# First full version: raw Bass macaron block (MoE FFN, RWKV-6 attention, MoE FFN), five hand-synchronised engines, two sequence halves overlapped

A Trainium2 kernel in raw Bass, reviewed for correctness before it was run.

## The reference

~~~python
import numpy as np
import jax
import jax.numpy as jnp
def _softmax(x, axis=-1):
    return jax.nn.softmax(x, axis=axis)
def _gelu(x):
    return jax.nn.gelu(x, approximate=True)
def _silu(x):
    return jax.nn.silu(x)
def _sigmoid(x):
    return jax.nn.sigmoid(x)
def _layernorm(x, axis=-1, eps=1e-05):
    m = jnp.mean(x, axis=axis, keepdims=True)
    v = jnp.var(x, axis=axis, keepdims=True)
    return (x - m) / jnp.sqrt(v + eps)
def _scatter_add(tgt, idx, src, axis=0):
    return tgt.at[idx].add(src)
def _segment_sum(src, seg, n):
    return jax.ops.segment_sum(src, seg, n)
kernel_name = 'mk_macaron_d1_jaxref_r8_d4d0e9'
def setup_inputs(seed: int=0):
    np.random.seed(seed)
    _w = jnp.asarray
    def _L0_attn_setup():
        import jax, jax.numpy as jnp
        import numpy as np
        EPS = 1e-05
        key = jax.random.key(seed)
        ks = jax.random.split(key, 16)
        B, T, D = (8, 256, 128)
        Hh, KD, VD, LR, GLR = (4, 64, 128, 32, 64)
        s = 0.02
        w = lambda k, shape: jax.random.normal(k, shape, jnp.float32) * s
        return {'hidden_states': jax.random.normal(ks[0], (B, T, D), jnp.float32), 'mu_x': w(ks[1], (D,)), 'W_x1': w(ks[2], (5 * LR, D)), 'W_x2': w(ks[3], (D, 5 * LR)), 'x_bias': jnp.zeros((5, D), jnp.float32), 'W_r': w(ks[4], (KD, D)), 'W_k': w(ks[5], (KD, D)), 'W_v': w(ks[6], (VD, D)), 'W_g': w(ks[7], (VD, D)), 'A_w': w(ks[8], (GLR, D)), 'B_w': w(ks[9], (KD, GLR)), 'b_w': jnp.zeros((KD,), jnp.float32), 'bonus': w(ks[10], (Hh, KD // Hh)), 'gn_weight': jnp.ones((VD,), jnp.float32), 'gn_bias': jnp.zeros((VD,), jnp.float32), 'W_o': w(ks[11], (D, VD))}
    _L0_attn_in = _L0_attn_setup()
    def _L0_ffn_setup():
        import jax, jax.numpy as jnp
        import numpy as np
        B, N, C, F, E, K = (2, 256, 128, 512, 8, 2)
        key = jax.random.key(seed)
        k = jax.random.split(key, 6)
        xavier1 = float(np.sqrt(6.0 / (C + F)))
        xavier2 = float(np.sqrt(6.0 / (F + C)))
        return {'x': jax.random.normal(k[0], (B, N, C), dtype=jnp.float32), 'router_w': jax.random.normal(k[1], (E, C), dtype=jnp.float32) * 0.01, 'w1': jax.random.uniform(k[2], (E, F, C), dtype=jnp.float32, minval=-xavier1, maxval=xavier1), 'b1': jnp.zeros((E, F), dtype=jnp.float32), 'w2': jax.random.uniform(k[3], (E, C, F), dtype=jnp.float32, minval=-xavier2, maxval=xavier2), 'b2': jnp.zeros((E, C), dtype=jnp.float32)}
    _L0_ffn_in = _L0_ffn_setup()
    _d = {'L0_attn_hidden_states': _L0_attn_in['hidden_states'], 'L0_attn_mu_x': _L0_attn_in['mu_x'], 'L0_attn_W_x1': _L0_attn_in['W_x1'], 'L0_attn_W_x2': _L0_attn_in['W_x2'], 'L0_attn_x_bias': _L0_attn_in['x_bias'], 'L0_attn_W_r': _L0_attn_in['W_r'], 'L0_attn_W_k': _L0_attn_in['W_k'], 'L0_attn_W_v': _L0_attn_in['W_v'], 'L0_attn_W_g': _L0_attn_in['W_g'], 'L0_attn_A_w': _L0_attn_in['A_w'], 'L0_attn_B_w': _L0_attn_in['B_w'], 'L0_attn_b_w': _L0_attn_in['b_w'], 'L0_attn_bonus': _L0_attn_in['bonus'], 'L0_attn_gn_weight': _L0_attn_in['gn_weight'], 'L0_attn_gn_bias': _L0_attn_in['gn_bias'], 'L0_attn_W_o': _L0_attn_in['W_o'], 'L0_ffn_router_w': _L0_ffn_in['router_w'], 'L0_ffn_w1': _L0_ffn_in['w1'], 'L0_ffn_b1': _L0_ffn_in['b1'], 'L0_ffn_w2': _L0_ffn_in['w2'], 'L0_ffn_b2': _L0_ffn_in['b2']}
    _x0 = _d['L0_attn_hidden_states']
    _d['L0_attn_hidden_states'] = jax.random.normal(jax.random.fold_in(jax.random.key(seed), 1), (2, 1024, 128), dtype=_x0.dtype)
    del _x0
    return _d
def reference(L0_attn_hidden_states, L0_attn_mu_x, L0_attn_W_x1, L0_attn_W_x2, L0_attn_x_bias, L0_attn_W_r, L0_attn_W_k, L0_attn_W_v, L0_attn_W_g, L0_attn_A_w, L0_attn_B_w, L0_attn_b_w, L0_attn_bonus, L0_attn_gn_weight, L0_attn_gn_bias, L0_attn_W_o, L0_ffn_router_w, L0_ffn_w1, L0_ffn_b1, L0_ffn_w2, L0_ffn_b2):
    def _L0_attn_ref(hidden_states, mu_x, W_x1, W_x2, x_bias, W_r, W_k, W_v, W_g, A_w, B_w, b_w, bonus, gn_weight, gn_bias, W_o):
        import jax, jax.numpy as jnp
        import numpy as np
        EPS = 1e-05
        B, T, D = hidden_states.shape
        Hh = bonus.shape[0]
        x = hidden_states
        shifted = jnp.pad(x, ((0, 0), (1, 0), (0, 0)))[:, :T]
        delta = shifted - x
        lr = W_x1.shape[0] // 5
        z = jnp.tanh((x + delta * mu_x) @ W_x1.T).reshape(B, T, 5, lr)
        mus = jnp.einsum('blnr,dnr->blnd', z, W_x2.reshape(D, 5, lr)) + x_bias
        r_mu, w_mu, k_mu, v_mu, g_mu = (mus[:, :, i] for i in range(5))
        r = (x + delta * r_mu) @ W_r.T
        w = jnp.tanh((x + delta * w_mu) @ A_w.T) @ B_w.T + b_w
        k = (x + delta * k_mu) @ W_k.T
        v = (x + delta * v_mu) @ W_v.T
        g = (x + delta * g_mu) @ W_g.T
        K = W_r.shape[0] // Hh
        V = W_v.shape[0] // Hh
        r = r.reshape(B, T, Hh, K)
        k = k.reshape(B, T, Hh, K)
        w = -jnp.exp(w.reshape(B, T, Hh, K))
        v = v.reshape(B, T, Hh, V)
        u = bonus
        def step(S, inp):
            q_t, k_t, v_t, w_t = inp
            kv = k_t[..., :, None] * v_t[..., None, :]
            o_t = jnp.einsum('bhk,bhkv->bhv', q_t, S + u[None, :, :, None] * kv)
            S = jnp.exp(w_t)[..., None] * S + kv
            return (S, o_t)
        S0 = jnp.zeros((B, Hh, K, V), dtype=x.dtype)
        xs = (jnp.swapaxes(r, 0, 1), jnp.swapaxes(k, 0, 1), jnp.swapaxes(v, 0, 1), jnp.swapaxes(w, 0, 1))
        _, o = jax.lax.scan(step, S0, xs)
        o = jnp.swapaxes(o, 0, 1)
        mean = o.mean(-1, keepdims=True)
        var = o.var(-1, keepdims=True)
        o = (o - mean) / jnp.sqrt(var + EPS)
        o = o.reshape(B, T, Hh * V) * gn_weight + gn_bias
        o = o * jax.nn.silu(g)
        return o @ W_o.T
    def _L0_ffn_ref(x, router_w, w1, b1, w2, b2):
        import jax, jax.numpy as jnp
        import numpy as np
        B, N, C, F, E, K = (2, 256, 128, 512, 8, 2)
        Bb, Nn, Cc = x.shape
        x_flat = x.reshape(-1, Cc)
        logits = jnp.einsum('tc,ec->te', x_flat, router_w)
        probs = jax.nn.softmax(logits, axis=-1)
        top_w, top_idx = jax.lax.top_k(probs, K)
        top_w = top_w / (jnp.sum(top_w, axis=-1, keepdims=True) + 1e-09)
        h = jnp.einsum('tc,efc->tef', x_flat, w1) + b1[None]
        h = jax.nn.relu(h)
        y = jnp.einsum('tef,ecf->tec', h, w2) + b2[None]
        sel = jnp.take_along_axis(y, top_idx[:, :, None], axis=1)
        out = jnp.einsum('tkc,tk->tc', sel, top_w)
        return out.reshape(Bb, Nn, Cc)
    x = L0_attn_hidden_states
    x = x + 0.5 * _L0_ffn_ref(_layernorm(x, axis=-1), L0_ffn_router_w, L0_ffn_w1, L0_ffn_b1, L0_ffn_w2, L0_ffn_b2)
    x = x + _L0_attn_ref(_layernorm(x, axis=-1), L0_attn_mu_x, L0_attn_W_x1, L0_attn_W_x2, L0_attn_x_bias, L0_attn_W_r, L0_attn_W_k, L0_attn_W_v, L0_attn_W_g, L0_attn_A_w, L0_attn_B_w, L0_attn_b_w, L0_attn_bonus, L0_attn_gn_weight, L0_attn_gn_bias, L0_attn_W_o)
    x = x + 0.5 * _L0_ffn_ref(_layernorm(x, axis=-1), L0_ffn_router_w, L0_ffn_w1, L0_ffn_b1, L0_ffn_w2, L0_ffn_b2)
    return x
_drawn_inputs = setup_inputs
def setup_inputs(seed=0):
    import zlib
    import numpy as np
    out = dict(_drawn_inputs(seed))
    spreads = {'L0_attn_x_bias': (0.0, 0.379),
     'L0_attn_b_w': (0.0, 0.8),
     'L0_attn_gn_weight': (1.0, 0.6),
     'L0_attn_gn_bias': (0.0, 0.8),
     'L0_ffn_b1': (0.0, 0.1),
     'L0_ffn_b2': (0.0, 0.1)}
    factors = {'L0_attn_mu_x': 8.0,
     'L0_attn_W_x1': 8.0,
     'L0_attn_W_x2': 8.0,
     'L0_attn_A_w': 8.0,
     'L0_attn_B_w': 8.0,
     'L0_attn_bonus': 8.0}
    for name, (base, spread) in spreads.items():
        noise = np.random.default_rng([zlib.crc32(name.encode()), seed]).standard_normal(out[name].shape)
        drawn = base * np.exp(spread * noise) if base else spread * noise
        out[name] = jnp.asarray(drawn.astype(out[name].dtype))
    for name, factor in factors.items():
        out[name] = (out[name] * factor).astype(out[name].dtype)
    return out
~~~

## The kernel

A first version; none has passed the check yet.

The kernel runs both FFNs and the recurrent attention in one program, with tokens in two halves so that one half's attention overlaps the other half's expert FFN. Expert matmuls use fp32r operands split into a rounded part and a remainder, which keeps near-fp32 accuracy. The recurrence runs as 32 per-value `tensor_tensor_scan`s per half. Selection matmuls spread v over key partitions, and reduction matmuls collect q·S. SBUF regions and all eight PSUM banks are shared over phases, with every hand-over carried by counting semaphores.

~~~python
from contextlib import ExitStack
import concourse.bass as bass
from concourse import mybir
ALU = mybir.AluOpType
ACT = mybir.ActivationFunctionType
AX = mybir.AxisListType
F32 = mybir.dt.float32
F32R = mybir.dt.float32r
P = 128
NB = 2
NT = 512
E, FC = 8, 4
STEPS = NB * E
KD, NH, NV = 16, 4, 32
NG, VG = 2, 16
BH = NB * NH
EPS = 1e-5
STAGES = [(0, None), (1, 0), (0, 1), (1, None)]
LN_OF_FFN = [0, 2, 4, 5]
LN_OF_ATT = {0: 1, 1: 3}
H32, HS, TS, QS, SS = 4, 6, 4, 8, 4
C_ID, C_RED, C_CEN, C_AVG, C_BET, C_TIE = 0, 128, 256, 512, 640, 768
C_SEL = C_TIE + 64
C_ALL = C_SEL + VG * P
W_X1, W_X2, W_X2B, W_R, W_K, W_A, W_B = 0, 160, 288, 416, 480, 544, 608
W_V = 672
W_G = W_V + NG * NB * P
W_O = W_G + NG * NB * P
W_RT = W_O + NG * NB * P
W_B1, W_B2 = W_RT + E, W_RT + E + E * FC
W_MU, W_XB = W_B2 + E, W_B2 + E + 1
W_BW, W_U, W_GW, W_GB = W_XB + 5, W_XB + 6, W_XB + 7, W_XB + 7 + NG
W_ALL = W_GB + NG
def program(nc, xT_in, wexp_in, small_in, const_in, out):
    with ExitStack() as ctx:
        def sb(name, shape, dt=F32):
            return ctx.enter_context(nc.sbuf_tensor(name, shape, dt))
        def sem(name):
            return ctx.enter_context(nc.semaphore(name))
        xT = sb("xT", [P, 2, NB, NT])
        pool_a = sb("pool_a", [P, 10 * NT])
        wraw = pool_a[:, 0:4 * NT].rearrange("p (a n) -> p a n", a=2)
        sel_raw = pool_a[:, 4 * NT:8 * NT]
        u = pool_a[:, :].rearrange("p (i b n) -> p i b n", i=5, b=NB)
        kv = pool_a[:, 0:2 * NT].rearrange("p (a n) -> p a n", a=2)
        o = pool_a[:, 2 * NT:4 * NT].rearrange("p (g n) -> p g n", g=NG)
        S = pool_a[:, 4 * NT:4 * NT + SS * (NT + 1)].rearrange("p (a n) -> p a n", a=SS)
        whi = sb("whi", [P, E, 2, FC, P], F32R)
        wlo = sb("wlo", [P, E, 2, FC, P], F32R)
        small = sb("small", [P, W_ALL])
        const = sb("const", [P, C_SEL])
        sel = sb("sel", [P, VG, P], F32R)
        rwh = sb("rwh", [P, 2, E], F32R)
        mv = sb("mv", [P, 8, 2])
        bst = sb("bst", [P, 8, 6])
        std = sb("std", [P, 8])
        rstd = sb("rstd", [P, 8])
        epsc = sb("epsc", [P, 1])
        xnt = sb("xnt", [P, 8, P])
        aw = xnt[:, 0:4, :].rearrange("p a n -> p (a n)")
        quk = xnt[:, 4:8, :].rearrange("p a n -> p (a n)")
        xhi = sb("xhi", [P, NB, NT], F32R)
        xlo = sb("xlo", [P, NB, NT], F32R)
        rt = sb("rt", [P, 8, 8, E])
        rs = sb("rs", [P, 8, 8])
        gate = sb("gate", [P, 8, E])
        G = sb("G", [P, 2, NT])
        h32 = sb("h32", [P, H32, NT])
        hhi = sb("hhi", [P, HS, NT], F32R)
        hlo = sb("hlo", [P, HS, NT], F32R)
        gy = sb("gy", [P, 2, NT])
        xa = sb("xa", [P, NB, NT + 1])
        qs = sb("qs", [P, QS, NT])
        delta, xm, z0, z1 = qs[:, 0:2, :], qs[:, 2:4, :], qs[:, 4:6, :], qs[0:32, 6:8, :]
        mix = h32
        q = sb("q", [P, NT])
        kk = sb("kk", [P, NT])
        dec = sb("dec", [P, NT])
        vhi = sb("vhi", [P, NG, NT], F32R)
        vlo = sb("vlo", [P, NG, NT], F32R)
        sg = sb("sg", [P, NG, NT])
        carry = sb("carry", [P, NV])
        U = [ctx.enter_context(nc.psum_tensor(f"U{i}", [P, NT], F32)) for i in range(3)]
        Y = [ctx.enter_context(nc.psum_tensor(f"Y{i}", [P, NT], F32)) for i in range(2)]
        R = [ctx.enter_context(nc.psum_tensor(f"R{i}", [P, NT], F32)) for i in range(2)]
        OB = ctx.enter_context(nc.psum_tensor("OB", [P, NT], F32))
        MIXB = U + Y + R + [OB]
        ident = const[:, C_ID:C_ID + P]
        tie = const[:, C_TIE:C_TIE + 64].rearrange("p (t e) -> p t e", e=E)
        def w(at, n, rows=slice(0, P)):
            return small[rows, at:at + n]
        x_in, w_in, small_l, const_l, sel_l, out_done = sem("x_in"), [sem("w_in0"), sem("w_in1")], sem("small_in"), sem("const_in"), sem("sel_in"), sem("out_done")
        whi_s, wlo_s, setup = sem("w_hi"), sem("w_lo"), sem("setup")
        ln_src, ln_var, ln_std, ln_nrm, ln_T = (sem(n) for n in ("ln_src", "ln_var", "ln_std", "ln_nrm", "ln_T"))
        xn_hi, xn_lo, xa_rdy = sem("xn_hi"), sem("xn_lo"), sem("xa_rdy")
        lg, lg_sub, p_exp, gates = sem("logits"), sem("logits_sub"), sem("p_exp"), sem("gates")
        up, h_f, h_hi, h_lo = sem("up"), sem("h_f"), sem("h_hi"), sem("h_lo")
        g_T, g_c, down, comb, acc = sem("g_T"), sem("g_c"), sem("down"), sem("comb"), sem("acc")
        dch, pch, ach = sem("dve_chain"), sem("pool_chain"), sem("act_chain")
        xm_r, z_p, z_r, mus, mterm, u_r = sem("xm_r"), sem("z_p"), sem("z_r"), sem("mus"), sem("mterm"), sem("u_r")
        pr, aw_r, wb_r, att_in = sem("proj"), sem("aw_r"), sem("wb_r"), sem("att_in")
        sg_r, quk_r, bet, bv_r, vlo_r, bet_c, sel_r = sem("sg_r"), sem("quk_r"), sem("beta"), sem("bv_r"), sem("vlo_r"), sem("beta_c"), sem("sel_r")
        vb, kv_r, st_r, qs_r, red, o_r = sem("vb"), sem("kv_r"), sem("st_r"), sem("qs_r"), sem("red"), sem("o_r")
        seed, xa_prev, s_zero = sem("seed"), sem("xa_prev"), sem("s_zero")
        cen, sq_r, var_p, sd_r, yo_r, yp, x_att = sem("cen"), sem("sq_r"), sem("var_p"), sem("sd_r"), sem("yo_r"), sem("yp"), sem("x_att")
        block = ctx.enter_context(nc.Block())
        @block.sync
        def _(sp):
            xi = xT_in.rearrange("p (h b n) -> p h b n", h=2, b=NB)
            sp.dma_start(xT[:, 0, :, :], xi[:, 0]).then_inc(x_in, 16)
            sp.dma_start(const[:, :], const_in[:, 0:C_SEL]).then_inc(const_l, 16)
            for e in range(E):
                if e >= 2:
                    sp.wait_ge(whi_s, e - 1)
                    sp.wait_ge(wlo_s, e - 1)
                sp.dma_start(wraw[:, e % 2, :], wexp_in[:, e * 2 * NT:(e + 1) * 2 * NT]).then_inc(w_in[e % 2], 16)
                if e == 1:
                    sp.dma_start(small[:, :], small_in).then_inc(small_l, 16)
            sp.dma_start(sel_raw, const_in[:, C_SEL:C_ALL]).then_inc(sel_l, 16)
            sp.dma_start(xT[:, 1, :, :], xi[:, 1]).then_inc(x_in, 16)
            ov = out.rearrange("p (h b n) -> p h b n", h=2, b=NB)
            for s in (2, 3):
                for b in range(NB):
                    sp.wait_ge(acc, s * STEPS + (b + 1) * E)
                    sp.dma_start(ov[:, s - 2, b], xT[:, s - 2, b, :]).then_inc(out_done, 16)
            sp.wait_ge(out_done, 64)
        @block.tensor
        def _(pe):
            mm = pe.matmul
            def norm(L, half):
                for b in range(NB):
                    for t in range(4):
                        last = pe.transpose(U[b][:, t * P:(t + 1) * P], xT[:, half, b, t * P:(t + 1) * P], ident)
                last.then_inc(ln_src, 1)
                pe.wait_ge(ln_nrm, L + 1)
                for b in range(NB):
                    for t in range(4):
                        last = pe.transpose(R[b][:, t * P:(t + 1) * P], xnt[:, 4 * b + t, :], ident)
                last.then_inc(ln_T, 1)
            def router(s):
                pe.wait_ge(xn_hi, 2 * s + 2)
                pe.wait_ge(xn_lo, 2 * s + 2)
                for b in range(NB):
                    for t in range(4):
                        dst = OB[:, (4 * b + t) * E:(4 * b + t + 1) * E]
                        for n, (x, r) in enumerate(((xlo, 1), (xlo, 0), (xhi, 1), (xhi, 0))):
                            last = mm(dst, x[:, b, t * P:(t + 1) * P], rwh[:, r, :], start=(n == 0), stop=(n == 3))
                last.then_inc(lg, 1)
            def ffn_up(s, i, f):
                b, e = divmod(i, E)
                n = (s * STEPS + i) * FC + f
                if n >= 3:
                    pe.wait_ge(h_f, n - 2)
                dst = U[n % 3][:, :]
                mm(dst, wlo[:, e, 0, f, :], xhi[:, b, :], start=True, stop=False)
                mm(dst, whi[:, e, 0, f, :], xlo[:, b, :], start=False, stop=False)
                mm(dst, whi[:, e, 0, f, :], xhi[:, b, :], start=False, stop=True).then_inc(up, 1)
            def ffn_down(s, i, f):
                b, e = divmod(i, E)
                g = s * STEPS + i
                n = g * FC + f
                if f == 0 and g >= 2:
                    pe.wait_ge(comb, g - 1)
                pe.wait_ge(h_lo, n + 1)
                dst = Y[g % 2][:, :]
                mm(dst, wlo[:, e, 1, f, :], hhi[:, n % HS, :], start=(f == 0), stop=False)
                mm(dst, whi[:, e, 1, f, :], hlo[:, n % HS, :], start=False, stop=False)
                last = mm(dst, whi[:, e, 1, f, :], hhi[:, n % HS, :], start=False, stop=(f == FC - 1))
                last.then_inc(down, 1)
            def gates_out(s, i, bank):
                b, e = divmod(i, E)
                for t in range(4):
                    col = gate[:, 4 * b + t, e:e + 1].to_broadcast([P, P])
                    last = pe.transpose(R[bank][:, t * P:(t + 1) * P], col, ident)
                last.then_inc(g_T, 1)
            def v_spread(h, m, bank):
                g, j = order(m)
                mm(R[bank][:, :], sel[:, j, :], vlo[:, g, :], start=True, stop=False)
                mm(R[bank][:, :], sel[:, j, :], vhi[:, g, :], start=False, stop=True).then_inc(vb, 1)
            def reduce(h, n):
                pe.wait_ge(qs_r, h * NV + 4 * n + 4)
                if n % 4 == 0:
                    pe.wait_ge(o_r, h * NG + n // 4)
                c0 = C_RED + 32 * (n % 4)
                for c in range(4):
                    last = mm(OB[32 * c:32 * c + 32, :], const[:, c0:c0 + 32], qs[:, (4 * n + c) % QS, :],
                              start=(n % 4 == 0), stop=(n % 4 == 3))
                last.then_inc(red, 1)
            def attention_in(h):
                L = LN_OF_ATT[h]
                norm(L, h)
                pe.wait_ge(xm_r, h + 1)
                pe.wait_ge(xa_rdy, 2 * h + 2)
                for b in range(NB):
                    mm(U[b][:, :], w(W_X1, P), xm[:, b, :], start=True, stop=True)
                    mm(Y[b][0:32, :], w(W_X1 + P, 32), xm[:, b, :], start=True, stop=True).then_inc(z_p, 1)
                pe.wait_ge(z_r, 4 * h + 4)
                for n in range(5 * NB):
                    i, b = divmod(n, NB)
                    if n >= 8:
                        pe.wait_ge(mterm, 10 * h + n - 7)
                    lhsT = w(W_X2, P, slice(32 * i, 32 * i + 32)) if i < 4 else w(W_X2B, P, slice(0, 32))
                    rhs = z0[32 * i:32 * i + 32, b, :] if i < 4 else z1[:, b, :]
                    mm(MIXB[n % 8][:, :], lhsT, rhs, start=True, stop=True).then_inc(mus, 1)
                pe.wait_ge(mterm, 10 * h + 10)
                pe.wait_ge(u_r, 10 * h + 10)
                for b in range(NB):
                    hb = slice(64 * b, 64 * b + 64)
                    mm(U[2][hb, :], w(W_A, 64), u[:, 1, b, :], start=True, stop=True)
                    mm(U[0][hb, :], w(W_R, 64), u[:, 0, b, :], start=True, stop=True)
                    last = mm(U[1][hb, :], w(W_K, 64), u[:, 2, b, :], start=True, stop=True)
                last.then_inc(pr, 1)
                for g in range(NG):
                    for b in range(NB):
                        last = mm(Y[g][:, :], w(W_V + (g * NB + b) * P, P), u[:, 3, b, :], start=(b == 0), stop=(b == 1))
                    last.then_inc(pr, 1)
                for g in range(NG):
                    for b in range(NB):
                        last = mm(R[g][:, :], w(W_G + (g * NB + b) * P, P), u[:, 4, b, :], start=(b == 0), stop=(b == 1))
                    last.then_inc(pr, 1)
                pe.wait_ge(aw_r, h + 1)
                for b in range(NB):
                    hb = slice(64 * b, 64 * b + 64)
                    last = mm(OB[hb, :], w(W_B, 64, hb), aw[hb, :], start=True, stop=True)
                last.then_inc(wb_r, 1)
                pe.wait_ge(quk_r, h + 1)
                mm(U[2][:, :], const[:, C_BET:C_BET + P], quk[:, :], start=True, stop=True).then_inc(bet, 1)
            def attention_out(h):
                pe.wait_ge(o_r, NG * (h + 1))
                for g in range(NG):
                    for g2 in range(NG):
                        c0 = C_CEN if g == g2 else C_CEN + P
                        last = mm(U[g][:, :], const[:, c0:c0 + P], o[:, g2, :], start=(g2 == 0), stop=(g2 == 1))
                    last.then_inc(cen, 1)
                pe.wait_ge(sq_r, NG * (h + 1))
                for g in range(NG):
                    last = mm(U[2][:, :], const[:, C_AVG:C_AVG + P], xm[:, g, :], start=(g == 0), stop=(g == 1))
                last.then_inc(var_p, 1)
                pe.wait_ge(yo_r, NG * (h + 1))
                pe.wait_ge(comb, (h + 2) * STEPS)
                for b in range(NB):
                    for g in range(NG):
                        last = mm(Y[b][:, :], w(W_O + (g * NB + b) * P, P), o[:, g, :], start=(g == 0), stop=(g == 1))
                    last.then_inc(yp, 1)
            pe.wait_ge(const_l, 16)
            pe.wait_ge(x_in, 16)
            for s, (half, h) in enumerate(STAGES):
                if s == 1:
                    pe.wait_ge(x_in, 32)
                if h is not None:
                    if h == 0:
                        pe.wait_ge(small_l, 16)
                    pe.wait_ge(acc, s * STEPS)
                    pe.wait_ge(g_c, s * STEPS)
                    attention_in(h)
                    pe.wait_ge(bv_r, NG * (h + 1))
                    pe.wait_ge(att_in, h + 1)
                    pe.wait_ge(sel_r, 1)
                    pe.wait_ge(vlo_r, NG * (h + 1))
                    pe.wait_ge(sg_r, NG * (h + 1))
                if s >= 2:
                    pe.wait_ge(x_att, NB * (s - 1))
                    pe.wait_ge(g_c, s * STEPS)
                norm(LN_OF_FFN[s], half)
                router(s)
                nr = 0
                for i in range(STEPS + 1):
                    for f in range(FC):
                        if i < STEPS:
                            if s == 0:
                                pe.wait_ge(wlo_s, i % E + 1)
                                pe.wait_ge(whi_s, i % E + 1)
                            ffn_up(s, i, f)
                        if i > 0:
                            ffn_down(s, i - 1, f)
                    if i < STEPS:
                        g = s * STEPS + i
                        pe.wait_ge(gates, s + 1)
                        if h is None:
                            if i >= 2:
                                pe.wait_ge(g_c, g - 1)
                            gates_out(s, i, i % 2)
                        else:
                            if i >= 1:
                                pe.wait_ge(kv_r, h * NV + 2 * i - 1)
                            gates_out(s, i, i % 2)
                            if i >= 1:
                                pe.wait_ge(kv_r, h * NV + 2 * i)
                            v_spread(h, 2 * i, (i + 1) % 2)
                            pe.wait_ge(g_c, g + 1)
                            v_spread(h, 2 * i + 1, i % 2)
                            if i >= 3 and i % 2 == 1:
                                reduce(h, (i - 3) // 2)
                if h is not None:
                    reduce(h, 7)
                    attention_out(h)
        @block.scalar
        def _(act):
            def split_w(e):
                act.wait_ge(w_in[e % 2], 16 * (e // 2 + 1))
                act.activation(whi[:, e].rearrange("p a f n -> p (a f n)"), wraw[:, e % 2, :], ACT.Copy).then_inc(whi_s, 1)
            def norm_std(L):
                act.wait_ge(ln_var, L + 1)
                act.activation(std[:, :], mv[:, :, 1], ACT.Sqrt, bias=epsc[:, 0:1]).then_inc(ln_std, 1)
                act.wait_ge(ln_T, L + 1)
            def attention_in(h):
                norm_std(LN_OF_ATT[h])
                for b in range(NB):
                    act.activation(xa[:, b, 1:NT + 1], R[b][:, :], ACT.Copy).then_inc(xa_rdy, 1)
                for b in range(NB):
                    act.wait_ge(z_p, NB * h + b + 1)
                    act.activation(z0[:, b, :], U[b][:, :], ACT.Tanh).then_inc(z_r, 1)
                    act.activation(z1[:, b, :], Y[b][0:32, :], ACT.Tanh).then_inc(z_r, 1)
                act.wait_ge(pr, 5 * h + 1)
                act.activation(aw[:, :], U[2][:, :], ACT.Tanh).then_inc(aw_r, 1)
                act.activation(q[:, :], U[0][:, :], ACT.Copy).then_inc(ach, 1)
                act.activation(kk[:, :], U[1][:, :], ACT.Copy).then_inc(ach, 1)
                for g in range(NG):
                    act.wait_ge(pr, 5 * h + 2 + g)
                    act.activation(vhi[:, g, :], Y[g][:, :], ACT.Copy).then_inc(ach, 1)
                for g in range(NG):
                    act.wait_ge(pr, 5 * h + 4 + g)
                    act.activation(sg[:, g, :], R[g][:, :], ACT.Tanh, scale=0.5).then_inc(ach, 1)
                act.wait_ge(wb_r, h + 1)
                act.activation(dec[:, :], OB[:, :], ACT.Exp, bias=w(W_BW, 1)).then_inc(ach, 1)
                act.wait_ge(ach, 7 * (h + 1))
                act.activation(dec[:, :], dec[:, :], ACT.Exp, scale=-1.0).then_inc(att_in, 1)
                act.wait_ge(bet, h + 1)
                act.activation(aw[:, :], U[2][:, :], ACT.Copy).then_inc(bet_c, 1)
            def attention_out(h):
                for g in range(NG):
                    act.wait_ge(cen, NG * h + g + 1)
                    act.activation(xm[:, g, :], U[g][:, :], ACT.Square).then_inc(sq_r, 1)
                act.wait_ge(var_p, h + 1)
                act.activation(quk[:, :], U[2][:, :], ACT.Sqrt, bias=epsc[:, 0:1]).then_inc(sd_r, 1)
            act.wait_ge(setup, 1)
            split_w(0)
            split_w(1)
            for s, (half, h) in enumerate(STAGES):
                if h is not None:
                    attention_in(h)
                norm_std(LN_OF_FFN[s])
                for b in range(NB):
                    act.activation(xhi[:, b, :], R[b][:, :], ACT.Copy).then_inc(xn_hi, 1)
                act.wait_ge(lg_sub, s + 1)
                act.activation(rt[:, 1].rearrange("p t e -> p (t e)"), rt[:, 0].rearrange("p t e -> p (t e)"), ACT.Exp).then_inc(p_exp, 1)
                for i in range(STEPS):
                    g = s * STEPS + i
                    if s == 0 and i == 0:
                        act.wait_ge(small_l, 16)
                    for f in range(FC):
                        n = g * FC + f
                        e = i % E
                        act.wait_ge(up, n + 1)
                        if n >= H32:
                            act.wait_ge(h_lo, n - H32 + 1)
                        act.activation(h32[:, n % H32, :], U[n % 3][:, :], ACT.Relu,
                                       bias=w(W_B1 + e * FC + f, 1)).then_inc(h_f, 1)
                    act.wait_ge(g_T, g + 1)
                    if g >= 2:
                        act.wait_ge(comb, g - 1)
                    act.activation(G[:, g % 2, :], R[i % 2][:, :], ACT.Copy).then_inc(g_c, 1)
                    if s == 0 and i + 2 < E:
                        split_w(i + 2)
                if h is not None:
                    attention_out(h)
        @block.vector
        def _(dve):
            count = [0]
            def link(ins):
                count[0] += 1
                ins.then_inc(dch, 1)
                dve.wait_ge(dch, count[0])
            def split_w(e):
                dve.wait_ge(w_in[e % 2], 16 * (e // 2 + 1))
                dve.wait_ge(whi_s, e + 1)
                dve.tensor_tensor(wlo[:, e].rearrange("p a f n -> p (a f n)"), wraw[:, e % 2, :],
                                  whi[:, e].rearrange("p a f n -> p (a f n)"), ALU.subtract).then_inc(wlo_s, 1)
            def norm(L):
                dve.wait_ge(ln_src, L + 1)
                for t in range(8):
                    last = dve.bn_stats(bst[:, t, :], U[t // 4][:, t % 4 * P:(t % 4 + 1) * P])
                link(last)
                for t in range(8):
                    last = dve.bn_aggr(mv[:, t, :], bst[:, t, :])
                last.then_inc(ln_var, 1)
                dve.wait_ge(ln_std, L + 1)
                link(dve.reciprocal(rstd[:, :], std[:, :]))
                for t in range(8):
                    last = dve.tensor_scalar(xnt[:, t, :], U[t // 4][:, t % 4 * P:(t % 4 + 1) * P],
                                             mv[:, t, 0:1], rstd[:, t:t + 1], ALU.subtract, ALU.mult)
                last.then_inc(ln_nrm, 1)
            def bc(x):
                return x.rearrange("p (t a) -> p t a", a=1).to_broadcast([P, 8, E])
            def route(s):
                dve.wait_ge(lg, s + 1)
                L = OB[:, 0:8 * E].rearrange("p (t e) -> p t e", e=E)
                link(dve.tensor_reduce(rs[:, 0], L, AX.X, ALU.max))
                dve.tensor_tensor(rt[:, 0], L, bc(rs[:, 0]), ALU.subtract).then_inc(lg_sub, 1)
                dve.wait_ge(p_exp, s + 1)
                link(dve.tensor_reduce(rs[:, 1], rt[:, 1], AX.X, ALU.add))
                link(dve.reciprocal(rs[:, 2], rs[:, 1]))
                link(dve.tensor_tensor(rt[:, 2], rt[:, 1], bc(rs[:, 2]), ALU.mult))
                pp, ch = rt[:, 2], []
                for n in range(2):
                    m = rs[:, 3 + n]
                    link(dve.tensor_reduce(m, pp, AX.X, ALU.max))
                    link(dve.tensor_tensor(rt[:, 3], pp, bc(m), ALU.is_equal))
                    link(dve.tensor_tensor(rt[:, 3], rt[:, 3], tie, ALU.mult))
                    link(dve.tensor_reduce(rs[:, 5], rt[:, 3], AX.X, ALU.max))
                    link(dve.tensor_tensor(rt[:, 4 + n], tie, bc(rs[:, 5]), ALU.is_equal))
                    if n == 0:
                        link(dve.scalar_tensor_tensor(out=flat(rt[:, 6]), in0=flat(rt[:, 4]), scalar=-2.0, in1=flat(pp), op0=ALU.mult, op1=ALU.add))
                        pp = rt[:, 6]
                link(dve.tensor_tensor(rt[:, 7], rt[:, 4], rt[:, 5], ALU.add))
                link(dve.tensor_tensor(rt[:, 3], rt[:, 7], rt[:, 2], ALU.mult))
                link(dve.scalar_tensor_tensor(out=rs[:, 6], in0=rs[:, 3], scalar=1e-9, in1=rs[:, 4], op0=ALU.add, op1=ALU.add))
                link(dve.reciprocal(rs[:, 7], rs[:, 6]))
                link(dve.tensor_scalar(rs[:, 5], rs[:, 7], 0.5, None, ALU.mult))
                dve.tensor_tensor(gate[:, :, :], rt[:, 3], bc(rs[:, 5]), ALU.mult).then_inc(gates, 1)
            def flat(x):
                return x.rearrange("p t e -> p (t e)")
            def combine(s, i):
                g = s * STEPS + i
                dve.wait_ge(down, (g + 1) * FC)
                dve.wait_ge(g_c, g + 1)
                if g >= 2:
                    dve.wait_ge(acc, g - 1)
                dve.scalar_tensor_tensor(out=gy[:, g % 2, :], in0=Y[g % 2][:, :], scalar=w(W_B2 + i % E, 1),
                                         in1=G[:, g % 2, :], op0=ALU.add, op1=ALU.mult).then_inc(comb, 1)
            def attention_in(h):
                norm(LN_OF_ATT[h])
                dve.wait_ge(xa_rdy, 2 * h + 2)
                if h == 0:
                    link(dve.memset(xa[:, :, 0:1], 0.0))
                link(dve.tensor_tensor(delta[:, :, :], xa[:, :, 0:NT], xa[:, :, 1:NT + 1], ALU.subtract))
                dve.scalar_tensor_tensor(out=xm[:, :, :], in0=delta[:, :, :], scalar=w(W_MU, 1),
                                         in1=xa[:, :, 1:NT + 1], op0=ALU.mult, op1=ALU.add).then_inc(xm_r, 1)
                for n in range(10):
                    i, b = divmod(n, NB)
                    dve.wait_ge(mus, 10 * h + n + 1)
                    if n >= TS:
                        dve.wait_ge(u_r, 10 * h + n - TS + 1)
                    dve.scalar_tensor_tensor(out=mix[:, n % TS, :], in0=MIXB[n % 8][:, :], scalar=w(W_XB + i, 1),
                                             in1=delta[:, b, :], op0=ALU.add, op1=ALU.mult).then_inc(mterm, 1)
                dve.wait_ge(ach, 7 * h + 2)
                dve.scalar_tensor_tensor(out=quk[:, :], in0=q[:, :], scalar=w(W_U, 1), in1=kk[:, :],
                                         op0=ALU.mult, op1=ALU.mult).then_inc(quk_r, 1)
                for g in range(NG):
                    dve.wait_ge(ach, 7 * h + 3 + g)
                    dve.tensor_tensor(vlo[:, g, :], Y[g][:, :], vhi[:, g, :], ALU.subtract).then_inc(vlo_r, 1)
                for g in range(NG):
                    dve.wait_ge(ach, 7 * h + 5 + g)
                    dve.scalar_tensor_tensor(out=sg[:, g, :], in0=sg[:, g, :], scalar=1.0, in1=R[g][:, :],
                                             op0=ALU.add, op1=ALU.mult).then_inc(sg_r, 1)
                dve.wait_ge(bet_c, h + 1)
                for g in range(NG):
                    dve.tensor_tensor(o[:, g, :], Y[g][:, :], aw, ALU.mult).then_inc(bv_r, 1)
                if h == 0:
                    dve.memset(S[:, :, 0:1], 0.0).then_inc(s_zero, 1)
            def scan(h, m):
                n = h * NV + m
                dve.wait_ge(vb, n + 1)
                if n >= 2:
                    dve.wait_ge(st_r, n - 1)
                dve.tensor_tensor(kv[:, n % 2, :], R[v_bank(m)][:, :], kk[:, :], ALU.mult).then_inc(kv_r, 1)
                if n >= SS:
                    dve.wait_ge(qs_r, n - SS + 1)
                init = 0.0
                if h == 1:
                    dve.wait_ge(seed, m + 1)
                    init = carry[:, m:m + 1]
                dve.wait_ge(kv_r, n + 1)
                dve.tensor_tensor_scan(S[:, n % SS, 1:NT + 1], dec[:, :], kv[:, n % 2, :], init,
                                       ALU.mult, ALU.add).then_inc(st_r, 1)
            def take_o(h, g):
                dve.wait_ge(red, h * 8 + 4 * g + 4)
                dve.tensor_tensor(o[:, g, :], OB[:, :], o[:, g, :], ALU.add).then_inc(o_r, 1)
            def attention_out(h):
                dve.wait_ge(sd_r, h + 1)
                link(dve.reciprocal(aw[:, :], quk[:, :]))
                for g in range(NG):
                    link(dve.tensor_tensor(z0[:, g, :], U[g][:, :], aw[:, :], ALU.mult))
                    link(dve.tensor_scalar(z0[:, g, :], z0[:, g, :], w(W_GW + g, 1), w(W_GB + g, 1), ALU.mult, ALU.add))
                    dve.scalar_tensor_tensor(out=o[:, g, :], in0=z0[:, g, :], scalar=0.5, in1=sg[:, g, :],
                                             op0=ALU.mult, op1=ALU.mult).then_inc(yo_r, 1)
                for b in range(NB):
                    dve.wait_ge(yp, NB * h + b + 1)
                    dve.tensor_tensor(xT[:, h, b, :], Y[b][:, :], xT[:, h, b, :], ALU.add).then_inc(x_att, 1)
            dve.memset(epsc[:, :], EPS).then_inc(setup, 1)
            dve.wait_ge(const_l, 16)
            for s, (half, h) in enumerate(STAGES):
                if h is not None:
                    attention_in(h)
                if s == 0:
                    split_w(0)
                norm(LN_OF_FFN[s])
                if s == 0:
                    split_w(1)
                    dve.wait_ge(small_l, 16)
                    link(dve.tensor_copy(rwh[:, 0, :], w(W_RT, E)))
                    link(dve.tensor_tensor(rwh[:, 1, :], w(W_RT, E), rwh[:, 0, :], ALU.subtract))
                for b in range(NB):
                    dve.wait_ge(xn_hi, 2 * s + b + 1)
                    dve.tensor_tensor(xlo[:, b, :], R[b][:, :], xhi[:, b, :], ALU.subtract).then_inc(xn_lo, 1)
                route(s)
                for i in range(STEPS):
                    for f in range(FC):
                        n = (s * STEPS + i) * FC + f
                        dve.wait_ge(h_hi, n + 1)
                        if n >= HS:
                            dve.wait_ge(down, n - HS + 1)
                        dve.tensor_tensor(hlo[:, n % HS, :], h32[:, n % H32, :], hhi[:, n % HS, :], ALU.subtract).then_inc(h_lo, 1)
                    if s == 0 and i + 2 < E:
                        split_w(i + 2)
                    if s == 0 and i == E:
                        dve.wait_ge(sel_l, 16)
                        dve.tensor_copy(sel[:, :, :].rearrange("p j n -> p (j n)"), sel_raw).then_inc(sel_r, 1)
                    if i >= 1:
                        combine(s, i - 1)
                    if h is not None:
                        if i >= 1:
                            scan(h, 2 * i - 2)
                            scan(h, 2 * i - 1)
                        if i == 10:
                            take_o(h, 0)
                if h is not None:
                    scan(h, 2 * STEPS - 2)
                    scan(h, 2 * STEPS - 1)
                combine(s, STEPS - 1)
                if h is not None:
                    take_o(h, 1)
                    attention_out(h)
        @block.gpsimd
        def _(pool):
            def split_h(s, i):
                for f in range(FC):
                    n = (s * STEPS + i) * FC + f
                    pool.wait_ge(h_f, n + 1)
                    if n >= HS:
                        pool.wait_ge(down, n - HS + 1)
                    pool.tensor_copy(hhi[:, n % HS, :], h32[:, n % H32, :]).then_inc(h_hi, 1)
            def add_y(s, half, i):
                b, g = i // E, s * STEPS + i
                pool.wait_ge(comb, g + 1)
                if g >= 1:
                    pool.wait_ge(acc, g)
                pool.tensor_tensor(xT[:, half, b, :], xT[:, half, b, :], gy[:, g % 2, :], ALU.add).then_inc(acc, 1)
            def read_state(h, m):
                n = h * NV + m
                pool.wait_ge(st_r, n + 1)
                if n >= QS:
                    pool.wait_ge(red, (n - QS) // 4 + 1)
                pool.tensor_tensor(qs[:, n % QS, :], q[:, :], S[:, n % SS, 0:NT], ALU.mult).then_inc(qs_r, 1)
                if h == 0:
                    pool.tensor_copy(carry[:, m:m + 1], S[:, n % SS, NT:NT + 1]).then_inc(pch, 1)
            def seed_state(m):
                n = NV + m
                pool.wait_ge(pch, m + 1)
                pool.wait_ge(qs_r, n - SS + 1)
                pool.tensor_copy(S[:, n % SS, 0:1], carry[:, m:m + 1]).then_inc(seed, 1)
            for s, (half, h) in enumerate(STAGES):
                if h is not None:
                    for n in range(10):
                        i, b = divmod(n, NB)
                        pool.wait_ge(mterm, 10 * h + n + 1)
                        pool.tensor_tensor(u[:, i, b, :], mix[:, n % TS, :], xa[:, b, 1:NT + 1], ALU.add).then_inc(u_r, 1)
                    if h == 0:
                        pool.wait_ge(u_r, 10)
                        pool.tensor_copy(xa[:, :, 0:1], xa[:, :, NT:NT + 1]).then_inc(xa_prev, 1)
                if h == 0:
                    pool.wait_ge(s_zero, 1)
                if h == 1:
                    pool.wait_ge(bv_r, 2 * NG)
                    for m in range(2):
                        seed_state(m)
                for i in range(STEPS):
                    split_h(s, i)
                    if i >= 1:
                        if h is not None:
                            for m in (2 * i - 2, 2 * i - 1):
                                read_state(h, m)
                                if h == 1 and m + 2 < NV:
                                    seed_state(m + 2)
                        add_y(s, half, i - 1)
                if h is not None:
                    for m in (2 * STEPS - 2, 2 * STEPS - 1):
                        read_state(h, m)
                add_y(s, half, STEPS - 1)
def order(m):
    g, r = divmod(m, VG)
    n, c = divmod(r, 4)
    return g, 4 * c + n
def v_bank(m):
    i, r = divmod(m, 2)
    return (i + 1) % 2 if r == 0 else i % 2
def lay_out(d):
    import numpy as np
    f = np.float32
    x = np.asarray(d["L0_attn_hidden_states"])
    xT = np.ascontiguousarray(x.reshape(NB, 2, NT, P).transpose(3, 1, 0, 2).reshape(P, 2 * NB * NT))
    w1, w2 = np.asarray(d["L0_ffn_w1"]), np.asarray(d["L0_ffn_w2"])
    wexp = np.zeros((P, E, 2, FC, P), f)
    wexp[:, :, 0] = w1.reshape(E, FC, P, P).transpose(3, 0, 1, 2)
    wexp[:, :, 1] = w2.reshape(E, P, FC, P).transpose(3, 0, 2, 1)
    s = np.zeros((P, W_ALL), f)
    g = {k[8:]: np.asarray(v) for k, v in d.items() if k.startswith("L0_attn_")}
    s[:, W_X1:W_X1 + 160] = g["W_x1"].T
    x2 = g["W_x2"].reshape(P, 5, 32).transpose(1, 2, 0)
    s[:, W_X2:W_X2 + P] = x2[:4].reshape(P, P)
    s[0:32, W_X2B:W_X2B + P] = x2[4]
    s[:, W_R:W_R + 64] = g["W_r"].T
    s[:, W_K:W_K + 64] = g["W_k"].T
    s[:, W_A:W_A + 64] = g["A_w"].T
    s[0:64, W_B:W_B + 64] = s[64:128, W_B:W_B + 64] = g["B_w"].T
    for at, name in ((W_V, "W_v"), (W_G, "W_g")):
        v = s[:, at:at + NG * NB * P].reshape(P, NG, NB, VG, NB, NH)
        src = g[name].reshape(NH, NG, VG, P).transpose(3, 1, 2, 0)
        for b in range(NB):
            v[:, :, b, :, b, :] = src
        s[:, at:at + NG * NB * P] = v.reshape(P, -1)
    v = np.zeros((VG, NB, NH, NG, NB, P), f)
    src = g["W_o"].reshape(P, NH, NG, VG).transpose(3, 1, 2, 0)
    for b in range(NB):
        v[:, b, :, :, b, :] = src
    s[:, W_O:W_O + NG * NB * P] = v.reshape(P, -1)
    s[:, W_RT:W_RT + E] = np.asarray(d["L0_ffn_router_w"]).T
    s[:, W_B1:W_B1 + E * FC] = np.asarray(d["L0_ffn_b1"]).reshape(E * FC, P).T
    s[:, W_B2:W_B2 + E] = np.asarray(d["L0_ffn_b2"]).T
    s[:, W_MU] = g["mu_x"]
    s[:, W_XB:W_XB + 5] = g["x_bias"].T
    s[:, W_BW] = np.tile(g["b_w"], NB)
    s[:, W_U] = np.tile(g["bonus"].reshape(-1), NB)
    for at, name in ((W_GW, "gn_weight"), (W_GB, "gn_bias")):
        src = g[name].reshape(NH, NG, VG).transpose(2, 0, 1)
        s[:, at:at + NG] = np.broadcast_to(src[:, None], (VG, NB, NH, NG)).reshape(P, NG)
    c = np.zeros((P, C_ALL), f)
    eye = np.eye(P, dtype=f)
    c[:, C_ID:C_ID + P] = eye
    bh_v, v_of = np.arange(P) % BH, np.arange(P) // BH
    bh_k = np.arange(P) // KD
    for j in range(VG):
        c[:, C_SEL + j * P:C_SEL + (j + 1) * P] = (v_of[:, None] == j) & (bh_v[:, None] == bh_k[None, :])
    for n in range(4):
        cols = np.arange(32)
        c[:, C_RED + 32 * n:C_RED + 32 * n + 32] = (cols[None, :] // BH == n) & (cols[None, :] % BH == bh_k[:, None])
    same = (bh_v[:, None] == bh_v[None, :]).astype(f) / NV
    c[:, C_CEN:C_CEN + P] = eye - same
    c[:, C_CEN + P:C_CEN + 2 * P] = -same
    c[:, C_AVG:C_AVG + P] = same
    c[:, C_BET:C_BET + P] = bh_k[:, None] == bh_v[None, :]
    c[:, C_TIE:C_TIE + 64] = np.tile(E - np.arange(E), 8)[None, :]
    return {"xT_dram": xT, "wexp_dram": wexp.reshape(P, -1), "small_dram": s, "const_dram": c}
def kernel(**inputs):
    import numpy as np
    import concourse.bacc as bacc
    from concourse.bass_utils import run_bass_kernel_spmd as run
    arrays = lay_out(inputs)
    nc = bacc.Bacc("TRN2", target_bir_lowering=False, num_devices=1)
    args = [nc.dram_tensor(n, a.shape, F32, kind="ExternalInput").ap() for n, a in arrays.items()]
    out = nc.dram_tensor("out_dram", (P, 2 * NB * NT), F32, kind="ExternalOutput").ap()
    program(nc, *args, out)
    r = run(nc, [arrays], core_ids=[0])
    y = r.results[0]["out_dram"].reshape(P, 2, NB, NT)
    return np.ascontiguousarray(y.transpose(2, 1, 3, 0).reshape(NB, 2 * NT, P))
~~~

## The check

The check is the build for the chip, then a run in the instruction-level simulator with its race detector on. The run must end, and the outputs must be finite and agree with the reference within bounds. The ways it can end:

A. it passes
B. a data race: two accesses to the same memory (SBUF, PSUM or DRAM) that nothing orders, a PSUM bank conflict among them
C. a semaphore race: a wait that different increments can meet, or an increment or clear that is not ordered with a wait and can change what the wait sees
D. deadlock or hang: instructions wait on each other for ever, whether the build finds the cycle, the simulator stops, or the run times out
E. NaN or inf turns up in an output or on the way
F. wrong values: finite, but they differ from the reference by more than the check allows
G. a read of memory that was never written or still holds another tile's data, or an access out of bounds
H. the build refuses the kernel: no space, an operand or instruction that the hardware rules do not allow, or a check of the builder such as low-precision accumulation
I. the chip stops the program with an error

## The review, before the run

**Space.** The SBUF tensors sum to 52,511 words, or 210,044 bytes per partition. The Trainium skill's SBUF page gives about 208 KiB (212,992 bytes) usable, so it fits with under 3 KB left. PSUM is 3 U + 2 Y + 2 R + OB = 8 banks.

**`pool_a` aliases.** `wraw` and `sel_raw` are consumed before Pool writes `u`, because DVE's `mterm` follows its splits and the `sel` copy. `o`, `kv` and `S` replace `u` only after `bet_c`, when PE has finished every projection. In the second half, `u` overwrites `o` after `x_att`, which waited on `yp`. Safe.

**`qs`, `xnt`, `h32` aliases.** `delta/xm/z0/z1` are finished before `read_state`, through `mterm` and `st_r`. The `aw/quk` of `attention_in` are finished before the next `norm`, through `bv_r`. `mix` is finished before Relu, through PE's `wait_ge(u_r, 10 * h + 10)`. Safe.

**Rings.** These hold in every stage because n and g are cumulative:
- U waits `h_f` n-2, and `h32` waits `h_lo` n-3.
- `hhi/hlo` wait `down` n-5.
- Y and G wait `comb` g-1, and `gy` waits `acc` g-1.

**R banks in attention stages.** Gate i uses R[i%2], v 2i uses the other bank, and v 2i+1 uses R[i%2] after `g_c`. At i+1 the gate waits `kv_r` 2i+1 and the next v waits 2i+2, which are exactly the last readers. `v_bank` agrees.

**`S` and `carry`.** This looks dangerous. `qs_r` is incremented before Pool's `tensor_copy(carry...)`, and DVE's scan waits only `qs_r`, n-SS+1. However, scan 2i-2 runs after DVE waited `h_hi` for step i, and Pool issues that after all of iteration i-1. The copy for m=2i-6 is in iteration i-2, so it is ordered. The final scans 30 and 31 are covered by step 15. `xa_prev` is never waited on, but the same later `h_hi` chain covers it.

**OB.** The router closes each group before the next `start`. `reduce` keeps four groups open in four different quadrants. The skill's PSUM page makes the written bits and their clearing per bank and quadrant, so these do not disturb each other. `take_o` and `o_r` separate n=3 from n=4.

**Counts.**
- `ach` is 7 per half and `pr` is 5. `z_r` is 4, `mus`/`mterm`/`u_r` are 10, and `red` is 8.
- `acc` is 16 per stage, and the output waits `s * STEPS + (b + 1) * E`.
- `x_in` is shared by two DMAs, but the second is issued after `whi_s` ≥ 6, which depends on PE having passed its first wait.

**Deadlock.** PE step i needs kv 2i-1 from DVE step i. That needs `down(i-1)`, already issued in PE step i, and v 2i-1 from PE step i-1. `reduce` at i needs `qs_r` 2i-2 from Pool step i-1. Seeds for step i come from Pool step i-1. Weight splits run two ahead of use. No cycle was found.

**Same-engine hazards.** Dependent DVE operations in `route`, `norm` and `attention_out` go through `link`, except `norm`'s read of `mv`, which goes through `ln_var` and `ln_std`. `dec` waits `ach`, `kv` waits `kv_r`, `carry` waits `pch`, and `xT` waits `acc`.

**Layouts.** For m=4n+c, `order(m)` gives 4c+n%4, which equals the partition group `C_RED` writes. W_v, W_g, W_o and the group-norm vectors agree on vg·8+b·4+head. The read uses `S[..., 0:NT]`, the state before the update, as the reference requires. The bonus term goes through `C_BET`. Token shift uses zero in the first half and the saved column in the second.

**Numerics.** The router keeps all four hi/lo products. Ties choose the lowest index. The 0.5 factors are in the gate and in silu. `b_w`, the epsilons and the biased variance match.

**Least trusted.** The tiled matmuls starting at partition 96, `z0[32 * i:32 * i + 32, b, :]` with i=3 and `OB[32 * c:32 * c + 32, :]` with c=3, give no explicit tile position. The TensorE page allows 96, but the builder must infer it. Next are builder acceptance of fp32r on Pool and at N=8, and the reliance on in-order completion behind a single `last.then_inc`.

A 0.58, B 0.11, C 0.03, D 0.05, E 0.02, F 0.07, G 0.02, H 0.11, I 0.01

Forecast: A

## The result

The version passed the check.

## Why

The pass shows that the ordering held in the simulated run under the race detector. The lines below explain why, by reading; no variant with a line removed is shown.

**R banks during attention.** Gate i uses `R[i%2]`. The last user of that bank is v 2i-2, spread with `(i + 1) % 2` one step earlier. `pe.wait_ge(kv_r, h * NV + 2 * i - 1)` means that m=2i-2 has been read. V 2i takes the other bank, last used by m=2i-1, and waits for `h * NV + 2 * i`. V 2i+1 follows the gate in one bank behind `g_c`. A first threshold smaller by one would let the gate transposes overwrite v 2i-2 while DVE may still read it (not run).

**State ring.** Pool increments `qs_r` before it copies `carry` from `S[:, n % SS, NT:NT + 1]`. DVE's `wait_ge(qs_r, n - SS + 1)` therefore does not cover that copy.
- Scan 2i-2 overwrites the slot of m=2i-6, copied in Pool iteration i-2. DVE has by then waited `h_hi` for step i, which Pool issues after iteration i-1.
- Scans 30 and 31 overwrite the slots of 26 and 27, copied in iteration 14. `h_hi` of step 15 covers them.

The cover comes from FFN work in the same loop. With `split_h` moved elsewhere, the `qs_r` wait alone would not order the copy (not run).

**OB.** `reduce` holds four groups open, one per 32-partition quadrant, each with `start=(n % 4 == 0)`. Since m=4n+c, `order(m)` gives 4c+n%4 within the group, and `C_RED` places it in row 32c+8(n%4)+bh, where the layout of `W_V` and `W_O` expects it. `wait_ge(o_r, h * NG + n // 4)` keeps n=4 out until `take_o(h, 0)` has read the bank. If two groups open in one quadrant both began with `start=True`, the second would clear the first's written bits, and the first would lose its partial sum.

**ACT and DVE on one PSUM bank.** Each bank that both read in one phase is passed on by a count. `xlo` waits `xn_hi` per bank. `vlo` waits `ach` 7h+3+g and `sg` waits 7h+5+g, which match the order q, kk, vhi, vhi, sg, sg, dec. DVE reads `U[g]` in `attention_out` only after `sd_r`, which follows ACT's `Square`. An `ach` count one too low in the `vlo` or `sg` wait would let both engines read one bank together (not run).

**`o` read back by DVE.** `take_o` reads the product counted by `bv_r`, and DVE itself never waits on `bv_r`. PE does, in `pe.wait_ge(bv_r, NG * (h + 1))`, and DVE later waits on PE work.

**Aliased SBUF.** `u` covers `wraw` and `sel_raw` only after DVE's `mterm`, which follows its splits and the `sel` copy. `kv`, `o` and `S` replace `u` after `bet_c`, when PE has finished all projections. `mix` gives way to Relu through `wait_ge(u_r, 10 * h + 10)`.

**Numbers.** The scan writes columns 1 to NT and the read takes `0:NT`, so q meets the state before the update. `carry` and `xa`'s column 0 carry the first half into the second. The router keeps all four hi/lo products, and `tie` picks the lowest index.

The result does not show the error against the bound, or which waits are needed and which are redundant. It shows that partition-96 matmul operands, fp32r written on Pool and the 210,044-byte layout are accepted, but not by what margin.

## On a chip

The PSUM skill page says that two engines on one bank and quadrant raise an error on the chip even when both only read, so the hand-overs between ACT and DVE must hold at real timings. By the code the pairs traced above are ordered by semaphore waits, some directly and some through PE. Nothing shown is a chip run, so accuracy with the chip's fp32r and activation tables stays open.

## The review in hindsight

The forecast of A was right. Two steps decided it. One was finding that `wait_ge(qs_r, n - SS + 1)` does not cover the `carry` copy, and then closing the gap by counting Pool iterations against the `h_hi` waits. The other was working out the R-bank rotation against the `kv_r` thresholds.

Two checks were left incomplete, though neither changes the outcome. The same-engine list says that dependent DVE operations in `route`, `norm` and `attention_out` go through `link` and adds some waits, but it omits `take_o`, which reads `o` with no DVE wait on `bv_r`, and the read of `sg` in `attention_out`, which has no DVE wait on `sg_r`. Their order runs through PE's waits and had to be traced. The review also never paired ACT reads with DVE reads of the same PSUM bank, such as `vhi` with `vlo`, although those are conflicts too and, for `vhi` with `vlo`, the `ach` numbering is what keeps them apart.

The place named as least trusted, operands at partition 96 without an explicit tile position, was accepted by the build.

## What to carry to other kernels

In a hand-synchronised kernel, check whether each semaphore is incremented before or after the last read of the buffer it guards. Where it is before, find the other chain that orders that read and note which loop work supplies it. Pair readers with readers as well as writers on every PSUM bank, and number the increments of a shared chain semaphore in code order against each wait. Where accumulation groups stay open together in one bank, check that none of them begins with `start=True` in a 32-partition quadrant where another is already open.
